# A change to a kernel

A Trainium2 kernel in raw Bass. Each change is traced through the code before it is run; then its result is given, and at the end why.

## The inputs

From the reference program:

~~~python
kernel_name = 'mk_xattn_seq_d2_seqx_r8_81db83'
~~~

The reference program's inputs, by name, type and shape:

~~~text
x: float32 [64, 64, 256]
ctx_2048: float32 [64, 64, 256]
mask_1x1xSxS2_fc1: float32 [1, 1, 64, 64]
mask_Bx1xSxS2_ff1: float32 [64, 1, 64, 64]
L0_xattn_ln1_s: float32 [256]
L0_xattn_ln1_b: float32 [256]
L0_xattn_w_qkv: float32 [256, 768]
L0_xattn_b_qkv: float32 [768]
L0_xattn_w_ao: float32 [256, 256]
L0_xattn_b_ao: float32 [256]
L0_xattn_ln2_s: float32 [256]
L0_xattn_ln2_b: float32 [256]
L0_xattn_w_q: float32 [256, 256]
L0_xattn_b_q: float32 [256]
L0_xattn_w_kv: float32 [256, 512]
L0_xattn_b_kv: float32 [512]
L0_xattn_w_co: float32 [256, 256]
L0_xattn_b_co: float32 [256]
L0_xattn_ln3_s: float32 [256]
L0_xattn_ln3_b: float32 [256]
L0_xattn_w1: float32 [256, 1024]
L0_xattn_b1: float32 [1024]
L0_xattn_w2: float32 [1024, 256]
L0_xattn_b2: float32 [256]
L1_xattn_ln1_w: float32 [256]
L1_xattn_ln1_b: float32 [256]
L1_xattn_ln2_w: float32 [256]
L1_xattn_ln2_b: float32 [256]
L1_xattn_maa_x: float32 [256]
L1_xattn_maa_w1: float32 [256, 160]
L1_xattn_maa_w2: float32 [5, 32, 256]
L1_xattn_maa_stack: float32 [1, 5, 256]
L1_xattn_time_decay: float32 [256]
L1_xattn_td_w1: float32 [256, 64]
L1_xattn_td_w2: float32 [64, 256]
L1_xattn_u: float32 [32, 8, 1]
L1_xattn_Wr: float32 [256, 256]
L1_xattn_Wk: float32 [256, 256]
L1_xattn_Wv: float32 [256, 256]
L1_xattn_Wg: float32 [256, 256]
L1_xattn_Wo: float32 [256, 256]
L1_xattn_gn_w: float32 [256]
L1_xattn_gn_b: float32 [256]
L1_xattn_ffn_maa_k: float32 [256]
L1_xattn_ffn_maa_r: float32 [256]
L1_xattn_Wfk: float32 [256, 256]
L1_xattn_Wfr: float32 [256, 256]
L1_xattn_Wfv: float32 [256, 256]
~~~

## The kernel

This version passes the check below. Parts that the changes do not touch are left out, as marked.

~~~python
import concourse.bass as bass
from concourse import mybir
from contextlib import ExitStack
import numpy as np
FP32 = mybir.dt.float32
ALU = mybir.AluOpType
ACT = mybir.ActivationFunctionType
AX = mybir.AxisListType
B, S, C = 64, 64, 256
P = 128
HALVES = C // P
TILES = B * S // P
# ... lines 13 to 22 left out
RH, RS = 32, 8
HPH = RH // HALVES
DM, DD, NMIX = 32, 64, 5
COLS = {}
for _name, _n in (("ln1_s", 2), ("ln1_b", 2), ("b_q_self", 2), ("b_k_self", 2), ("b_v_self", 2),
# ... lines 28 to 32 left out
    COLS[_name] = (sum(n for _, n in COLS.values()), _n)
NCOLS = sum(n for _, n in COLS.values())
# ... lines 35 to 40 left out
def semaphores(nc, ctx, *names):
    return [ctx.enter_context(nc.semaphore(n)) for n in names]
def col(core, name, i):
    return core.cols[:, COLS[name][0] + i:COLS[name][0] + i + 1]
def load_phase(core, dram):
    nc = core.nc
    whole = {name: (core.weights[name][:, :], dram[name]) for name in (*FIRST_WEIGHTS, *SECOND_WEIGHTS)}
    bias_rows = [(core.rows[:, n, :], dram["rows"][n:n + 1, :].partition_broadcast(P)) for n in range(3)]
    loads = {
        "self": [(core.cols[:, :], dram["cols"]), (core.ident[:, :], dram["ident"]), whole["w_qkv"],
                 (core.parity[:, :], dram["parity"]), (core.self_mask[:, :], dram["self_mask"]), *bias_rows,
                 whole["w_ao"]],
# ... lines 53 to 62 stand in the diff
        [prepared] = semaphores(nc, ctx, "prepared")
        x_loaded = semaphores(nc, ctx, *(f"x_part{i}_loaded" for i in range(parts)))
        block = ctx.enter_context(nc.Block())
        n = TILES // parts
        @block.sync
        def _(sp):
# ... lines 69 to 77 stand in the diff
                act.dma_start(dst, src).then_inc(core.loaded["self"], 16)
        @block.gpsimd
        def _(pool):
            nc.gpsimd.memset(core.vpad[:, :, :], 0.0).then_inc(prepared, 1)
            nc.gpsimd.memset(core.eps[:, :], EPS).then_inc(prepared, 1)
            nc.gpsimd.memset(core.k_heads[:, :, :, :], 0.0).then_inc(prepared, 1)
            pool.wait_ge(prepared, 3)
            for e in range(2):
                for b in range(BPT):
                    a = b * PW + 2 * HD + e
                    nc.gpsimd.memset(core.vpad[e * S:(e + 1) * S, :, a:a + 1], 1.0).then_inc(prepared, 1)
            pool.wait_ge(prepared, 7)
        @block.vector
        def _(dve):
            for i in range(parts):
                dve.wait_ge(x_loaded[i], 16)
# ... lines 94 to 99 stand in the diff
        step, var_ready, std_ready = semaphores(nc, ctx, f"{name}_step", f"{name}_var_ready", f"{name}_std_ready")
        block = ctx.enter_context(nc.Block())
        st = core.stats[:, :].rearrange("p (t s) -> p t s", s=6)
        mean_even, m2_even, mean_odd, m2_odd = (st[:, :, i] for i in (1, 2, 4, 5))
        a, b, c = (core.norm_tmp[:, i, :] for i in range(3))
        if phase:
            @block.sync
            def _(sp):
                sp.wait_ge(core.loaded[phase], core.load_counts[phase])
        @block.vector
        def _(dve):
            nc.vector.tensor_tensor(a, m2_even, m2_odd, ALU.add)
            nc.vector.tensor_tensor(b, mean_even, mean_odd, ALU.subtract)
            nc.vector.tensor_tensor(core.neg_mean[:, :], mean_even, mean_odd, ALU.add).then_inc(step, 1)
            dve.wait_ge(step, 1)
            nc.vector.tensor_tensor(b, b, b, ALU.mult).then_inc(step, 1)
            dve.wait_ge(step, 2)
            nc.vector.tensor_scalar(b, b, 0.25, None, ALU.mult).then_inc(step, 1)
            dve.wait_ge(step, 3)
            nc.vector.scalar_tensor_tensor(out=c, in0=a, scalar=1.0 / C, in1=b, op0=ALU.mult,
                                           op1=ALU.add).then_inc(var_ready, 1)
            dve.wait_ge(std_ready, 1)
            nc.vector.reciprocal(core.rstd[:, :], a).then_inc(step, 1)
            dve.wait_ge(step, 4)
            nc.vector.scalar_tensor_tensor(out=core.neg_mean[:, :], in0=core.neg_mean[:, :], scalar=-0.5,
                                           in1=core.rstd[:, :], op0=ALU.mult, op1=ALU.mult)
        @block.scalar
        def _(act):
            act.wait_ge(var_ready, 1)
            nc.scalar.activation(a, c, ACT.Sqrt, bias=core.eps[:, :]).then_inc(std_ready, 1)
def attention_phase(core, cross):
    nc = core.nc
    kind = "cross" if cross else "self"
    n = int(cross)
    ln_s, ln_b = ("ln2_s", "ln2_b") if cross else ("ln1_s", "ln1_b")
    wq, q0 = (core.w["w_q"], 0) if cross else (core.w["w_qkv"], 0)
    wk, k0 = (core.w["w_kv"], 0) if cross else (core.w["w_qkv"], C)
    wv, v0 = (core.w["w_kv"], C) if cross else (core.w["w_qkv"], 2 * C)
    wo = core.w["w_co"] if cross else core.w["w_ao"]
    with ExitStack() as ctx:
        def sb(name, shape):
            return ctx.enter_context(nc.sbuf_tensor(f"{kind}_{name}", shape, FP32))
# ... lines 142 to 153 left out
        encT = sb("encT", [P, HALVES, P]) if cross else None
        kvT = encT if cross else lnT
        tr, qk, vv, proj = (core.banks[i] for i in (0, 1, 2, 7))
        tr, trh = tr[:, 0:C], tr[:, C:2 * C]
# ... lines 158 to 163 left out
        [prepared] = semaphores(nc, ctx, f"{kind}_prepared")
        (xn_ready, xnT_ready, ln_ready, qk_ready, v_ready, q_copied, v_copied, scores_ready, masked, biased, max_ready,
         shifted, probs_ready, probsT_ready, probsT_copied, out_ready, recip_ready, heads_ready, headsT_ready,
         headsT_copied, proj_ready, x_ready, bias_added, enc_loaded, k_copied, k_spread_pool,
         k_spread_act) = semaphores(nc, ctx, *(f"{kind}_{s}" for s in names))
        block = ctx.enter_context(nc.Block())
        def there(t):
            return not isinstance(t, int) or t < TILES
        if cross:
            @block.sync
            def _(sp):
                def load(t):
                    sp.dma_start(encT[:, :, :], core.dram["enc"][:, :, ds(t, P)]).then_inc(enc_loaded, 16)
                load(0)
# ... lines 178 to 183 stand in the diff
                last = eng.tensor_tensor(
                    k_heads[rows, :, 2 * g:2 * g + 2, :],
                    kT[rows, :, :].unsqueeze(2).to_broadcast([32, HALVES * BPT, 2, S]),
                    core.parity[rows, :].unsqueeze(1).unsqueeze(3).to_broadcast([32, HALVES * BPT, 2, S]), ALU.mult)
            return last
        @block.gpsimd
        def _(pool):
            def add_bias(t):
                pool.wait_ge(xn_ready, t + 1)
                if later(t):
                    pool.wait_ge(k_spread_pool, t)
                xt = core.x[:, ds(t, C)]
                nc.gpsimd.tensor_tensor(xt, xt, core.rows[:, n, :], ALU.add).then_inc(bias_added, 1)
            def spread(t):
                pool.wait_ge(bias_added, t + 1)
                pool.wait_ge(k_copied, t + 1)
                spread_keys(nc.gpsimd, POOL_GROUPS).then_inc(k_spread_pool, 1)
            add_bias(0)
            spread(0)
            with pool.Fori(1, TILES) as t:
                add_bias(t)
                spread(t)
        @block.tensor
        def _(pe):
            def transpose_in(t):
# ... lines 209 to 213 left out
                for half in range(HALVES):
                    last = nc.tensor.transpose(tr[:, half * P:(half + 1) * P], xn[:, half * P:(half + 1) * P],
                                               core.ident[:, :])
                last.then_inc(xnT_ready, 1)
            def project_qk(t):
                pe.wait_ge(ln_ready, t + 1)
                if cross:
                    pe.wait_ge(enc_loaded, 16 * t + 16)
                for dst, w, c0, src in ((0, wq, q0, lnT), (HALVES, wk, k0, kvT)):
                    for half in range(HALVES):
                        for kb in range(HALVES):
                            last = nc.tensor.matmul(
                                qk[:, (dst + half) * P:(dst + half + 1) * P],
                                w[:, kb, c0 + half * P:c0 + (half + 1) * P], src[:, kb, :],
                                start=(kb == 0), stop=(kb == HALVES - 1))
                last.then_inc(qk_ready, 1)
            def project_v(t):
                if later(t):
                    pe.wait_ge(v_copied, t)
                for kb in range(HALVES):
                    last = nc.tensor.matmul(vv[:, 0:C], kvT[:, kb, :], wv[:, kb, v0:v0 + C],
                                            start=(kb == 0), stop=(kb == HALVES - 1))
# ... lines 236 to 276 left out
            def project_out(t):
# ... lines 278 to 280 left out
                for kb in range(HALVES):
                    last = nc.tensor.matmul(proj[:, 0:C], headsT[:, kb, :], wo[:, kb, :],
                                            start=(kb == 0), stop=(kb == HALVES - 1))
# ... lines 284 to 316 left out
        def _(act):
# ... lines 318 to 347 left out
            def spread(t, g):
                act.wait_ge(k_copied, t + 1)
                rows = slice(32 * g, 32 * (g + 1))
# ... lines 351 to 410 left out
            act.wait_ge(prepared, 1)
# ... lines 412 to 428 left out
        def _(dve):
# ... lines 430 to 452 left out
            def divide(t):
                dve.wait_ge(out_ready, t + 1)
                for b in range(BPT):
                    rows = slice(b * S, (b + 1) * S)
# ... lines 457 to 462 left out
                for b in range(BPT):
                    rows = slice(b * S, (b + 1) * S)
# ... lines 465 to 485 left out
            nc.vector.tensor_scalar_mul(core.q_bias[:, n, :], core.cols[:, b_q:b_q + 2], HD ** -0.5).then_inc(prepared, 1)
            mask, bias = (core.cross_mask, core.cross_bias) if cross else (core.self_mask, core.self_bias)
            nc.vector.tensor_scalar(bias[:, :], mask[:, :], -1.0, MASKED, ALU.add, ALU.mult).then_inc(prepared, 1)
            dve.wait_ge(prepared, 2)
# ... lines 490 to 496 left out
def gelu_phase(core):
    nc = core.nc
    n4 = 4
    runs, hidden = TILES // n4, F1 // P
    w1, w2 = core.w["w1"], core.w["w2"]
    with ExitStack() as ctx:
        def sb(name, shape):
            return ctx.enter_context(nc.sbuf_tensor(f"gelu_{name}", shape, FP32))
# ... lines 505 to 507 left out
        tr = core.banks[0:2]
# ... lines 509 to 511 left out
        (xn_ready, xnT_ready, ln_ready, up_ready, gelu_ready, down_ready, x_ready,
         bias_added) = semaphores(nc, ctx, *(f"gelu_{s}" for s in names))
        block = ctx.enter_context(nc.Block())
        @block.gpsimd
        def _(pool):
            with pool.Fori(0, runs) as s:
                pool.wait_ge(xn_ready, s + 1)
                xs = core.x[:, ds(s, n4 * C)].rearrange("p (j c) -> p j c", j=n4)
                nc.gpsimd.tensor_tensor(xs, xs, core.rows[:, 2, :].unsqueeze(1).to_broadcast([P, n4, C]),
                                        ALU.add).then_inc(bias_added, 1)
        @block.tensor
        def _(pe):
            def transpose(s):
# ... lines 525 to 527 left out
                for half in range(HALVES):
                    for j in range(n4):
                        last = nc.tensor.transpose(tr[half][:, j * P:(j + 1) * P],
                                                   xn[:, j, half * P:(half + 1) * P], core.ident[:, :])
                last.then_inc(xnT_ready, 1)
            def up(s):
                pe.wait_ge(ln_ready, s + 1)
                for h in range(hidden):
                    if h >= len(up_banks) or later(s):
                        pe.wait_ge(gelu_ready, s * hidden + h + 1 - len(up_banks))
                    for kb in range(HALVES):
                        last = nc.tensor.matmul(up_banks[h % len(up_banks)], w1[:, kb, h * P:(h + 1) * P],
                                                lnT[:, kb, :], start=(kb == 0), stop=(kb == HALVES - 1))
                    last.then_inc(up_ready, 1)
            def down(s):
# ... lines 543 to 545 left out
                for j in range(n4):
                    for h in range(hidden):
                        last = nc.tensor.matmul(down_banks[j // 2][:, (j % 2) * C:(j % 2 + 1) * C],
                                                hT[:, h, j * P:(j + 1) * P], w2[:, h, :],
# ... lines 550 to 562 left out
        @block.scalar
        def _(act):
            def copy_in(s):
                act.wait_ge(xnT_ready, s + 1)
                for half in range(HALVES):
                    last = nc.scalar.activation(lnT[:, half, :], tr[half], ACT.Identity,
                                                scale=col(core, "ln3_s", half), bias=col(core, "ln3_b", half))
                last.then_inc(ln_ready, 1)
            def gelus(s):
                if later(s):
                    act.wait_ge(down_ready, 2 * s)
                for h in range(hidden):
                    act.wait_ge(up_ready, s * hidden + h + 1)
                    nc.scalar.activation(hT[:, h, :], up_banks[h % len(up_banks)], ACT.Gelu_apprx_tanh,
                                         bias=col(core, "b1", h)).then_inc(gelu_ready, 1)
            copy_in(0)
            gelus(0)
            copy_in(1)
            with act.Fori(1, runs - 1) as s:
                gelus(s)
                copy_in(s + 1)
            gelus(runs - 1)
        @block.vector
        def _(dve):
            def normalise(s):
                if later(s):
                    dve.wait_ge(xnT_ready, s)
                for j in range(n4):
                    t = s * n4 + j
                    last = nc.vector.tensor_scalar(xn[:, j, :], core.x[:, ds(t, C)], core.rstd[:, ds(t, 1)],
                                                   core.neg_mean[:, ds(t, 1)], ALU.mult, ALU.add)
                last.then_inc(xn_ready, 1)
            def add_residual(s):
                for j in range(n4):
                    t = s * n4 + j
                    if j % 2 == 0:
                        dve.wait_ge(down_ready, 2 * s + j // 2 + 1)
                    if j == 0:
                        dve.wait_ge(bias_added, s + 1)
                    xt = core.x[:, ds(t, C)]
                    nc.vector.tensor_tensor(xt, down_banks[j // 2][:, (j % 2) * C:(j % 2 + 1) * C], xt,
                                            ALU.add).then_inc(x_ready, 1)
                for j in range(n4):
                    t = s * n4 + j
                    dve.wait_ge(x_ready, t + 1)
                    nc.vector.bn_stats(core.stats[:, ds(t, 6)], core.x[:, ds(t, C)])
            normalise(0)
            normalise(1)
            add_residual(0)
            with dve.Fori(1, runs - 1) as s:
                normalise(s + 1)
                add_residual(s)
            add_residual(runs - 1)
MIX = (1, 0, 3, 2, 4)
NW, NK, NR, NV, NG = range(NMIX)
CH = 2
RT = CH * P
# ... lines 620 to 629 left out
def recurrence_phase(core):
    nc = core.nc
    w = core.w
    with ExitStack() as ctx:
        def sb(name, shape):
            return ctx.enter_context(nc.sbuf_tensor(f"rec_{name}", shape, FP32))
        xn = sb("xn", [P, CH, C])
# ... lines 637 to 646 stand in the diff
        rT = sb("rT", [P, 2, HALVES, RT])
        vT = sb("vT", [P, 2, HALVES, RT])
        wT = sb("wT", [P, 2, HALVES * RB, S])
        bonus = sb("bonus", [P, HALVES, RT])
# ... lines 651 to 654 left out
        o_sq = sb("o_sq", [P, CH * C])
        mean = sb("mean", [P, CH * RH])
        tr, small = core.banks[0], core.banks[1]
        mix_banks, proj_banks = core.banks[2:4], core.banks[4:6]
        v_bank, o_bank = core.banks[6], core.banks[7]
        names = ("xn_ready xnT_ready xa_ready u_ready sx_ready xin_ready mixer_ready mixer_tanh mix_ready mixed_ready "
                 "xm_ready decay_ready decay_tanh proj_ready copied gate_ready gate_done decay_expd w_ready oT_ready "
                 "bonus_ready bonus_sum_ready vj_ready kv_ready slot_ready scanned read_ready pool_read_ready summed "
                 "o_bonus o_ready mean_ready o_stored sq_ready var_stored").split()
        sem = dict(zip(names, semaphores(nc, ctx, *(f"rec_{n}" for n in names))))
        (xn_ready, xnT_ready, xa_ready, u_ready, sx_ready, xin_ready, mixer_ready, mixer_tanh, mix_ready, mixed_ready,
         xm_ready, decay_ready, decay_tanh, proj_ready, copied, gate_ready, gate_done, decay_expd, w_ready, oT_ready,
         bonus_ready, bonus_sum_ready, vj_ready, kv_ready, slot_ready, scanned, read_ready, pool_read_ready, summed,
         o_bonus, o_ready, mean_ready, o_stored, sq_ready, var_stored) = (sem[n] for n in names)
        block = ctx.enter_context(nc.Block())
        def bodies(eng, body):
# ... lines 671 to 677 left out
        @block.gpsimd
        def _(pool):
# ... lines 680 to 694 left out
            def mix(s, m):
# ... lines 696 to 698 left out
                nc.gpsimd.tensor_tensor(
                    xm[:, m % 2, :, :].rearrange("p h (b t) -> p (h b) t", t=S),
                    mixed[:, m % 2, :, :].rearrange("p h (b t) -> p (h b) t", t=S),
                    xa[:, :, :, 1:S + 1].rearrange("p h b t -> p (h b) t"), ALU.add).then_inc(xm_ready, 1)
            def read(s, u, n):
                pool.wait_ge(scanned, s * GROUPS_R + n + 1)
                half, _ = group(n)
# ... lines 706 to 708 left out
            def body(s, u, more, _):
# ... lines 710 to 721 left out
        @block.tensor
        def _(pe):
            def transpose(s):
# ... lines 725 to 727 left out
                for half in range(HALVES):
                    for c in range(CH):
                        a = half * RT + c * P
                        last = nc.tensor.transpose(tr[:, a:a + P], xn[:, c, half * P:(half + 1) * P], core.ident[:, :])
                last.then_inc(xnT_ready, 1)
            def mixer(s):
                pe.wait_ge(xin_ready, s + 1)
                if later(s - 2):
                    pe.wait_ge(o_stored, s - 2)
                for kb in range(HALVES):
# ... lines 738 to 745 stand in the diff
                    pe.wait_ge(mixer_tanh, s + 1)
# ... lines 747 to 757 stand in the diff
                if m == NW:
                    pe.wait_ge(xa_ready, s + 1)
# ... lines 760 to 767 stand in the diff
                bank = proj_banks[m % 2]
                if later(s) and m == NK:
                    pe.wait_ge(copied, s * 3)
# ... lines 771 to 774 left out
                for half in range(HALVES):
                    for kb in range(HALVES):
                        last = nc.tensor.matmul(bank[:, half * RT:(half + 1) * RT], w[name][:, kb, half * P:(half + 1) * P],
                                                xm[:, m % 2, kb, :], start=(kb == 0), stop=(kb == HALVES - 1))
                last.then_inc(proj_ready, 1)
# ... lines 780 to 787 stand in the diff
                pe.wait_ge(u_ready, 1)
                if more:
                    pe.wait_ge(xa_ready, s + 2)
                else:
                    pe.wait_ge(decay_expd, s + 1)
                for half in range(HALVES):
                    last = nc.tensor.matmul(tr[:, 0:RT], u_sum[:, half, :], bonus[:, half, :],
                                            start=(half == 0), stop=(half == HALVES - 1))
                last.then_inc(bonus_sum_ready, 1)
            def transpose_out(s, tanhs):
                pe.wait_ge(o_ready, s + 1)
                pe.wait_ge(mixer_tanh, tanhs)
                for c in range(CH):
                    for jq in range(HALVES):
                        a = c * C + jq * P
                        last = nc.tensor.transpose(small[:, a:a + P], o[:, jq * RT + c * P:jq * RT + (c + 1) * P],
# ... lines 804 to 816 left out
            def sum_heads(s, q):
# ... lines 818 to 825 left out
                for jl in range(JQ):
                    rows = slice(jl * RH, (jl + 1) * RH)
                    states = st[:, q * JQ // JG + jl // JG, jl % JG, :, :].rearrange("p b t -> p (b t)")
                    last = nc.tensor.matmul(o_bank[rows, jq * RT:(jq + 1) * RT], core.head_sum[:, half, 0:RH], states,
# ... lines 830 to 870 left out
        @block.scalar
        def _(act):
            def normalise(s):
                if later(s):
                    act.wait_ge(xnT_ready, s)
                for c in range(CH):
                    t = s * CH + c
# ... lines 878 to 880 left out
            def copy_in(s):
# ... lines 882 to 884 left out
                for half in range(HALVES):
                    last = nc.scalar.activation(xa[:, half, :, 1:S + 1],
                                                tr[:, half * RT:(half + 1) * RT].rearrange("p (b t) -> p b t", t=S),
                                                ACT.Identity, scale=col(core, "r_ln1_w", half),
                                                bias=col(core, "r_ln1_b", half))
                last = nc.scalar.activation(xa[:, :, :, 0], core.state_rows[:, 1, :, ds(s, RB)], ACT.Copy)
                last.then_inc(xa_ready, 1)
# ... lines 892 to 903 stand in the diff
                    nc.scalar.activation(kT[:, u, :, :, :].rearrange("p h b t -> p (h b t)"), bank,
                                         ACT.Copy).then_inc(copied, 1)
                else:
                    dst = rT if m == NR else vT
                    nc.scalar.activation(dst[:, u, :, :].rearrange("p h t -> p (h t)"), bank, ACT.Copy).then_inc(copied, 1)
            def decay(s, u):
                act.wait_ge(decay_ready, s + 1)
                for half in range(HALVES):
                    last = nc.scalar.activation(decay_exp[:, half * RB:(half + 1) * RB, :].rearrange("p b t -> p (b t)"),
                                                tr[:, half * RT:(half + 1) * RT], ACT.Exp,
# ... lines 914 to 917 left out
            def square(s):
# ... lines 919 to 921 left out
                nc.scalar.activation(o_sq[:, :], core.o[:, ds(s, CH * C)], ACT.Square).then_inc(sq_ready, 1)
# ... lines 923 to 938 left out
                elif later(s - 1):
                    square(s - 2)
                if more2:
                    copy_in(s + 2)
            normalise(0)
            copy_in(0)
            normalise(1)
            mixer(0)
            projections(0, 0, 0)
            copy_in(1)
            bodies(act, body)
            square(RUNS - 2)
            square(RUNS - 1)
        @block.vector
        def _(dve):
            def mixer_input(s):
# ... lines 955 to 957 left out
                for half in range(HALVES):
                    last = nc.vector.scalar_tensor_tensor(
                        out=xin[:, half, :].rearrange("p (b t) -> p b t", t=S), in0=sx[:, half, :, :],
                        scalar=col(core, "maa_x", half), in1=xa[:, half, :, 1:S + 1], op0=ALU.mult, op1=ALU.add)
                last.then_inc(xin_ready, 1)
            def mix(s, m):
# ... lines 964 to 966 left out
                for half in range(HALVES):
                    last = nc.vector.scalar_tensor_tensor(
                        out=mixed[:, m % 2, half, :], in0=mix_banks[m % 2][:, half * RT:(half + 1) * RT],
# ... lines 970 to 1002 left out
            def add_bonus(s, u):
                dve.wait_ge(bonus_sum_ready, s + 1)
                nc.vector.tensor_tensor(bonus_v[:, :, :], vT[:, u, :, :],
                                        tr[:, 0:RT].unsqueeze(1).to_broadcast([P, HALVES, RT]),
# ... lines 1007 to 1014 left out
            def centre(s):
                dve.wait_ge(oT_ready, s + 1)
                nc.vector.tensor_reduce(out=mean[:, :].rearrange("p (c h) -> p c h", c=CH),
                                        in_=small.rearrange("p (c j h) -> p c h j", c=CH, j=RS),
                                        op=ALU.add, axis=AX.X).then_inc(mean_ready, 1)
                dve.wait_ge(mean_ready, s + 1)
                for c in range(CH):
                    last = nc.vector.scalar_tensor_tensor(
                        out=core.o[:, ds(s * CH + c, C)].rearrange("p (j h) -> p j h", j=RS),
                        in0=mean[:, c * RH:(c + 1) * RH].unsqueeze(1).to_broadcast([P, RS, RH]), scalar=-1.0 / RS,
                        in1=small[:, c * C:(c + 1) * C].rearrange("p (j h) -> p j h", j=RS), op0=ALU.mult, op1=ALU.add)
                last.then_inc(o_stored, 1)
            def sum_squares(s):
                dve.wait_ge(sq_ready, s + 1)
                nc.vector.tensor_reduce(out=core.var[:, ds(s, CH * RH)].rearrange("p (c h) -> p c h", c=CH),
                                        in_=o_sq[:, :].rearrange("p (c j h) -> p c h j", c=CH, j=RS),
                                        op=ALU.add, axis=AX.X).then_inc(var_stored, 1)
            def body(s, u, more, more2):
                if later(s):
                    add_up(s - 1)
                for n in range(GROUPS_R):
# ... lines 1036 to 1041 left out
                        mix(s + 1, n - 2)
                    if n == 1:
                        gate(s)
                    if n == 6 and later(s - 1):
                        sum_squares(s - 2)
                    if n == 7 and later(s):
                        centre(s - 1)
            nc.vector.memset(wT[:, :, :, 0], 0.0)
            for half in range(HALVES):
                last = nc.vector.tensor_scalar(u_sum[:, half, :], core.head_sum[:, half, :], col(core, "u", half), None,
                                               ALU.mult)
            last.then_inc(u_ready, 1)
            mixer_input(0)
            for m in range(NMIX):
# ... lines 1056 to 1071 left out
def gate_phase(core):
    nc = core.nc
    with ExitStack() as ctx:
        def sb(name, shape):
            return ctx.enter_context(nc.sbuf_tensor(f"gate_{name}", shape, FP32))
        rstd = sb("rstd", [P, TILES * RH])
        on = sb("on", [P, 2, CH * C])
        onT = sb("onT", [P, 2, HALVES * RT])
        yT = sb("yT", [P, 2, HALVES * RT])
        tr, proj = core.banks[0:2], core.banks[2:4]
        (std_ready, rstd_ready, on_ready, onT_ready, onT_copied, y_ready, proj_ready, x_ready) = semaphores(
            nc, ctx, *(f"gate_{s}" for s in ("std_ready", "rstd_ready", "on_ready", "onT_ready", "onT_copied",
                                             "y_ready", "proj_ready", "x_ready")))
        block = ctx.enter_context(nc.Block())
        @block.gpsimd
        def _(pool):
            def scale(s, u):
                pool.wait_ge(rstd_ready, s + 1)
                if later(s - 1):
                    pool.wait_ge(onT_ready, s - 1)
                heads = rstd[:, ds(s, CH * RH)].rearrange("p (c h) -> p c h", c=CH)
                nc.gpsimd.tensor_tensor(on[:, u, :].rearrange("p (c j h) -> p c j h", c=CH, j=RS),
                                        core.o[:, ds(s, CH * C)].rearrange("p (c j h) -> p c j h", c=CH, j=RS),
                                        heads.unsqueeze(2).to_broadcast([P, CH, RS, RH]), ALU.mult).then_inc(on_ready, 1)
            run_pairs(pool, scale)
        @block.tensor
        def _(pe):
            def transpose(s, u):
                pe.wait_ge(on_ready, s + 1)
                if later(s - 1):
                    pe.wait_ge(onT_copied, s - 1)
                for half in range(HALVES):
                    for c in range(CH):
                        a = half * RT + c * P
                        last = nc.tensor.transpose(tr[u][:, a:a + P], on[:, u, c * C + half * P:c * C + (half + 1) * P],
                                                   core.ident[:, :])
                last.then_inc(onT_ready, 1)
            def project(s, u):
                pe.wait_ge(y_ready, s + 1)
                if later(s - 1):
                    pe.wait_ge(x_ready, s - 1)
                for c in range(CH):
                    for kb in range(HALVES):
                        a = kb * RT + c * P
                        last = nc.tensor.matmul(proj[u][:, c * C:(c + 1) * C], yT[:, u, a:a + P], core.w["WoT"][:, kb, :],
                                                start=(kb == 0), stop=(kb == HALVES - 1))
                last.then_inc(proj_ready, 1)
            def body(s, u):
                if run_there(s + 2):
                    transpose(s + 2, u)
                project(s, u)
            transpose(0, 0)
            transpose(1, 1)
            run_pairs(pe, body)
        @block.scalar
        def _(act):
            def copy(s, u):
                act.wait_ge(onT_ready, s + 1)
                if later(s - 1):
                    act.wait_ge(y_ready, s - 1)
                for half in range(HALVES):
                    last = nc.scalar.activation(onT[:, u, half * RT:(half + 1) * RT],
                                                tr[u][:, half * RT:(half + 1) * RT],
                                                ACT.Identity, scale=col(core, "gn_w", half), bias=col(core, "gn_b", half))
                last.then_inc(onT_copied, 1)
            nc.scalar.activation(rstd[:, :], core.var[:, :], ACT.Sqrt, scale=1.0 / RS,
                                 bias=core.eps[:, :]).then_inc(std_ready, 1)
            run_pairs(act, copy)
        @block.vector
        def _(dve):
            def invert(s):
                std = rstd[:, ds(s, CH * RH)]
# ... lines 1144 to 1151 left out
            def add_residual(s, u):
                dve.wait_ge(proj_ready, s + 1)
                xs = core.x[:, ds(s, CH * C)]
                nc.vector.tensor_tensor(xs, proj[u], xs, ALU.add).then_inc(x_ready, 1)
            def make_stats(s):
                dve.wait_ge(x_ready, s + 1)
                for c in range(CH):
                    t = s * CH + c
# ... lines 1160 to 1176 left out
def channel_phase(core, out):
    nc = core.nc
    w = core.w
    with ExitStack() as ctx:
        def sb(name, shape):
            return ctx.enter_context(nc.sbuf_tensor(f"ch_{name}", shape, FP32))
# ... lines 1183 to 1189 left out
        tr, key, recept, value = (core.banks[2 * i:2 * i + 2] for i in range(4))
        names = ("xn_ready xnT_ready xc_ready first_slot sx_ready mixed_ready key_ready relu_ready kk_ready recept_ready "
                 "rr_ready value_ready rv_ready out_ready stored").split()
        (xn_ready, xnT_ready, xc_ready, first_slot, sx_ready, mixed_ready, key_ready, relu_ready, kk_ready, recept_ready,
         rr_ready, value_ready, rv_ready, out_ready, stored) = semaphores(nc, ctx, *(f"ch_{n}" for n in names))
        block = ctx.enter_context(nc.Block())
        @block.sync
        def _(sp):
            with sp.Fori(0, RUNS) as s:
                sp.wait_ge(out_ready, s + 1)
                sp.dma_start(out[:, ds(s, CH * C)], core.x[:, ds(s, CH * C)]).then_inc(stored, 16)
            sp.wait_ge(stored, 16 * RUNS)
        @block.gpsimd
        def _(pool):
            def square(s, u):
                pool.wait_ge(relu_ready, s + 1)
                if later(s):
                    pool.wait_ge(kk_ready, s)
                if later(s - 1):
                    pool.wait_ge(value_ready, s - 1)
                nc.gpsimd.tensor_tensor(kk[:, u, :], relu[:, u, :], relu[:, u, :], ALU.mult).then_inc(kk_ready, 1)
            run_pairs(pool, square)
        @block.tensor
        def _(pe):
# ... lines 1214 to 1233 left out
            def receptances(s, u):
                if later(s - 1):
                    pe.wait_ge(rr_ready, s - 1)
                for c in range(CH):
                    for kb in range(HALVES):
                        last = nc.tensor.matmul(recept[u][:, c * C:(c + 1) * C], xr[:, u, kb, c * P:(c + 1) * P],
                                                w["WfrT"][:, kb, :], start=(kb == 0), stop=(kb == HALVES - 1))
                last.then_inc(recept_ready, 1)
            def values(s, u):
# ... lines 1243 to 1245 left out
                for c in range(CH):
                    for kb in range(HALVES):
                        a = kb * RT + c * P
                        last = nc.tensor.matmul(value[u][:, c * C:(c + 1) * C], kk[:, u, a:a + P],
                                                w["WfvT"][:, kb, :], start=(kb == 0), stop=(kb == HALVES - 1))
# ... lines 1251 to 1264 left out
        @block.scalar
        def _(act):
            def copy_in(s, u):
                act.wait_ge(xnT_ready, s + 1)
                if later(s - 1):
                    act.wait_ge(mixed_ready, s - 1)
                for half in range(HALVES):
                    last = nc.scalar.activation(xc[:, u, half, :, 1:S + 1],
                                                tr[u][:, half * RT:(half + 1) * RT].rearrange("p (b t) -> p b t", t=S),
                                                ACT.Identity, scale=col(core, "r_ln2_w", half),
                                                bias=col(core, "r_ln2_b", half))
                last.then_inc(xc_ready, 1)
            def nonlinear(s, u):
                act.wait_ge(key_ready, s + 1)
                if later(s - 1):
                    act.wait_ge(kk_ready, s - 1)
                nc.scalar.activation(relu[:, u, :], key[u], ACT.Relu).then_inc(relu_ready, 1)
                act.wait_ge(recept_ready, s + 1)
                if later(s - 1):
                    act.wait_ge(out_ready, s - 1)
                nc.scalar.activation(rr[:, u, :], recept[u], ACT.Sigmoid).then_inc(rr_ready, 1)
            def body(s, u):
                if run_there(s + 2):
                    copy_in(s + 2, u)
                if run_there(s + 1):
                    nonlinear(s + 1, 1 - u)
            copy_in(0, 0)
            copy_in(1, 1)
            nonlinear(0, 0)
            run_pairs(act, body)
        @block.vector
        def _(dve):
            def normalise(s, u):
                if later(s - 1):
                    dve.wait_ge(xnT_ready, s - 1)
                for c in range(CH):
                    t = s * CH + c
# ... lines 1302 to 1304 left out
            def shift(s, u):
                nc.vector.tensor_copy(xc[:, u, :, :, 0], core.state_rows[:, 0, :, ds(s, RB)]).then_inc(first_slot, 1)
# ... lines 1307 to 1316 left out
                for half in range(HALVES):
                    for dst, name in ((xk, "ffn_maa_k"), (xr, "ffn_maa_r")):
                        last = nc.vector.scalar_tensor_tensor(
                            out=dst[:, u, half, :].rearrange("p (b t) -> p b t", t=S), in0=sx[:, half, :, :],
                            scalar=col(core, name, half), in1=xc[:, u, half, :, 1:S + 1], op0=ALU.mult, op1=ALU.add)
                last.then_inc(mixed_ready, 1)
            def finish(s, u):
# ... lines 1324 to 1327 left out
                xs = core.x[:, ds(s, CH * C)]
# ... lines 1329 to 1343 left out
FIRST_WEIGHTS = {"w_qkv": (2, 3 * C), "w_ao": (2, C), "w_q": (2, C), "w_kv": (2, 2 * C), "w_co": (2, C),
                 "w1": (2, F1), "w2": (8, C)}
SECOND_WEIGHTS = {"maa_w1": (2, NMIX * DM), "td_w1": (2, DD), "WrT": (2, C), "WkT": (2, C), "WvT": (2, C),
                  "WgT": (2, C), "WoT": (2, C), "WfkT": (2, C), "WfrT": (2, C), "WfvT": (2, C)}
def build(nc, dram, out):
    core = Core()
    core.nc, core.dram = nc, dram
    with ExitStack() as ctx:
        def sb(name, shape, scope=ctx):
            return scope.enter_context(nc.sbuf_tensor(name, shape, FP32))
        def weights(table, scope):
            for k, (kb, n) in table.items():
                core.weights[k] = sb(k, [P, kb * n], scope)
                core.w[k] = core.weights[k][:, :].rearrange("p (k n) -> p k n", k=kb)
        core.weights, core.w = {}, {}
        core.x = sb("x", [P, TILES * C])
        core.cols = sb("cols", [P, NCOLS])
        core.ident = sb("ident", [P, P])
        core.stats = sb("stats", [P, TILES * 6])
        core.norm_tmp = sb("norm_tmp", [P, 3, TILES])
        core.neg_mean = sb("neg_mean", [P, TILES])
        core.rstd = sb("rstd", [P, TILES])
        core.eps = sb("eps", [P, 1])
        core.psum = ctx.enter_context(nc.psum_tensor("psum", [P, 8 * 512], FP32))
# ... lines 1368 to 1375 stand in the diff
        phases = ("self", "cross", "gelu", "recurrent")
        core.loaded = dict(zip(phases, semaphores(nc, ctx, *(f"{phase}_weights_loaded" for phase in phases))))
        with ExitStack() as first:
            core.rows = sb("rows", [P, 3, C], first)
# ... lines 1380 to 1388 left out
            load_phase(core, dram)
            norm_phase(core, "norm1", "self")
            attention_phase(core, False)
            norm_phase(core, "norm2", "cross")
            attention_phase(core, True)
            norm_phase(core, "norm3", "gelu")
            gelu_phase(core)
        core.o = sb("o", [P, TILES * C])
        core.gate = sb("gate", [P, TILES * C])
        core.var = sb("var", [P, TILES * RH])
        norm_phase(core, "norm4", "recurrent")
# ... lines 1400 to 1403 left out
def lay_out(inputs):
# ... lines 1405 to 1410 left out
    def rows(w):
# ... lines 1412 to 1422 left out
    ctx = a["ctx_2048"]
    p = np.arange(P)
    out = {
        "x": rows(a["x"].reshape(B * S, C)),
        "cols": np.ascontiguousarray(np.concatenate([per_channel(vectors[k]) for k in COLS], axis=1)),
        "rows": np.ascontiguousarray(np.stack([a[L0 + "b_ao"], a[L0 + "b_co"], a[L0 + "b2"]])),
        "enc": np.ascontiguousarray(ctx.reshape(B * S, HALVES, P).transpose(2, 1, 0)),
        "cross_mask": rows(a["mask_Bx1xSxS2_ff1"].reshape(B * S, S)),
# ... lines 1431 to 1439 left out
    out["maa_w2"] = np.ascontiguousarray(a[L1 + "maa_w2"].reshape(NMIX * DM, C))
    out["td_w2"] = np.ascontiguousarray(a[L1 + "td_w2"])
    out["state_rows"] = np.ascontiguousarray(ctx[:, 0:2, :].reshape(B, 2, HALVES, P).transpose(3, 1, 2, 0))
    out["state0"] = np.ascontiguousarray(
        ctx[:, 2:2 + RS, :].reshape(B, HALVES, P, RS).transpose(2, 1, 3, 0).reshape(P, HALVES * RS, B))
    for k in FIRST_WEIGHTS:
        out[k] = rows(a[L0 + k])
    for k in SECOND_WEIGHTS:
# ... lines 1448 to 1450 left out
        out[k] = rows(by_value_column(w.T) if k == "WoT" else w.T) if k[0] == "W" else rows(w)
    return out
def kernel(**inputs):
# ... lines 1454 to 1457 left out
    dram = {k: nc.dram_tensor(f"in_{k}", v.shape, mybir.dt.from_np(v.dtype), kind="ExternalInput").ap()
            for k, v in arrays.items()}
    out = nc.dram_tensor("out", [P, TILES * C], FP32, kind="ExternalOutput").ap()
    build(nc, dram, out)
    result = run_bass_kernel_spmd(nc, [{f"in_{k}": v for k, v in arrays.items()}], core_ids=[0]).results[0]["out"]
    return np.ascontiguousarray(result.reshape(P, TILES, C).transpose(1, 0, 2).reshape(B, S, C))
~~~

## The check

Each version is built for the chip and then run in the instruction-level simulator with its race detector on. The run must end, and the outputs must be finite and agree with the reference within bounds. A version can fail by a data race, a semaphore race, a deadlock, NaN or inf, wrong values, a read of memory that it has not written, or a refusal by the build. The simulator fills memory that was never written with NaN and refuses most reads of bytes that still belong to an earlier tile.

## Change 1, to the kernel above

~~~diff
--- before.py
+++ after.py
@@ -53,10 +53,11 @@
         "cross": [(core.cross_mask[:, :], dram["cross_mask"]), whole["w_q"], whole["w_kv"], whole["w_co"]],
         "gelu": [whole["w1"], whole["w2"]],
         "recurrent": [(core.head_sum[:, :, :], dram["head_sum"]), (core.spread[:, :, :], dram["spread"]),
-                      (core.maa_w2a[:, :], dram["maa_w2"][0:P, :]), (core.maa_w2b[:, :], dram["maa_w2"][P:P + DM, :]),
-                      (core.td_w2[:, :], dram["td_w2"]), (core.state_rows[:, :, :, :], dram["state_rows"]),
+                      (core.maa_w2a[:, :], dram["maa_w2"][0:P, :]), *[(core.maa_w2b[c * DD:c * DD + DM, :], dram["maa_w2"][P:P + DM, :]) for c in range(CH)],
+                      *[(core.td_w2[c * DD:(c + 1) * DD, :], dram["td_w2"]) for c in range(CH)], (core.state_rows[:, :, :, :], dram["state_rows"]),
                       (core.state0[:, :, :], dram["state0"])] + [whole[name] for name in SECOND_WEIGHTS],
     }
+    core.loads = loads
     core.load_counts = {phase: 16 * len(group) for phase, group in loads.items()}
     with ExitStack() as ctx:
         parts = 4
@@ -69,9 +70,6 @@
             for i in range(parts):
                 cols = slice(i * n * C, (i + 1) * n * C)
                 sp.dma_start(core.x[:, cols], dram["x"][:, cols]).then_inc(x_loaded[i], 16)
-            for phase in ("cross", "gelu", "recurrent"):
-                for dst, src in loads[phase]:
-                    sp.dma_start(dst, src).then_inc(core.loaded[phase], 16)
         @block.scalar
         def _(act):
             for dst, src in loads["self"]:
@@ -94,6 +92,10 @@
                 with dve.Fori(i * n // 4, (i + 1) * n // 4) as r:
                     for j in range(4):
                         nc.vector.bn_stats(core.stats[:, ds(4 * r + j, 6)], core.x[:, ds(4 * r + j, C)])
+def load_later(core, sp):
+    for phase in ("cross", "gelu", "recurrent"):
+        for dst, src in core.loads[phase]:
+            sp.dma_start(dst, src).then_inc(core.loaded[phase], 16)
 def norm_phase(core, name, phase=None):
     nc = core.nc
     with ExitStack() as ctx:
@@ -178,6 +180,10 @@
                 with sp.Fori(1, TILES) as t:
                     sp.wait_ge(v_ready, t)
                     load(t)
+        else:
+            @block.sync
+            def _(sp):
+                load_later(core, sp)
         def spread_keys(eng, groups):
             for g in groups:
                 rows = slice(32 * g, 32 * (g + 1))
@@ -637,10 +643,11 @@
         xa = sb("xa", [P, HALVES, RB, S + 1])
         sx = sb("sx", [P, HALVES, RB, S])
         xin = sb("xin", [P, HALVES, RT])
-        mixer_a, mixer_b = sb("mixer_a", [P, RT]), sb("mixer_b", [DM, RT])
+        mixer_a = sb("mixer_a", [P, RT])
+        mixer_b = sb("mixer_b", [P, P])
         mixed = sb("mixed", [P, 2, HALVES, RT])
         xm = sb("xm", [P, 2, HALVES, RT])
-        decay_in = sb("decay_in", [DD, RT])
+        decay_in = sb("decay_in", [P, P])
         decay_exp = sb("decay_exp", [P, HALVES * RB, S])
         gate_tanh = sb("gate_tanh", [P, HALVES * RT])
         kT = sb("kT", [P, 2, HALVES, RB, S])
@@ -738,8 +745,9 @@
                     nc.tensor.matmul(small[:, 0:RT], w["maa_w1"][:, kb, 0:P], xin[:, kb, :],
                                      start=(kb == 0), stop=(kb == HALVES - 1))
                 for kb in range(HALVES):
-                    last = nc.tensor.matmul(small[0:DM, RT:2 * RT], w["maa_w1"][:, kb, P:P + DM], xin[:, kb, :],
-                                            start=(kb == 0), stop=(kb == HALVES - 1))
+                    for c in range(CH):
+                        last = nc.tensor.matmul(small[c * DD:c * DD + DM, RT:RT + P], w["maa_w1"][:, kb, P:P + DM],
+                                                xin[:, kb, c * P:(c + 1) * P], start=(kb == 0), stop=(kb == HALVES - 1))
                 last.then_inc(mixer_ready, 1)
             def mix(s, m):
                 if m == 0:
@@ -747,11 +755,17 @@
                 if later(s) or m >= 2:
                     pe.wait_ge(mixed_ready, s * NMIX + m - 1)
                 f = MIX[m]
-                rows = slice(f * DM, (f + 1) * DM) if f < 4 else slice(0, DM)
-                w2, x = (core.maa_w2a, mixer_a) if f < 4 else (core.maa_w2b, mixer_b)
-                for half in range(HALVES):
-                    last = nc.tensor.matmul(mix_banks[m % 2][:, half * RT:(half + 1) * RT],
-                                            w2[rows, half * P:(half + 1) * P], x[rows, :], start=True, stop=True)
+                for half in range(HALVES):
+                    out = mix_banks[m % 2][:, half * RT:(half + 1) * RT]
+                    if f < 4:
+                        rows = slice(f * DM, (f + 1) * DM)
+                        last = nc.tensor.matmul(out, core.maa_w2a[rows, half * P:(half + 1) * P], mixer_a[rows, :],
+                                                start=True, stop=True)
+                        continue
+                    for c in range(CH):
+                        rows = slice(c * DD, c * DD + DM)
+                        last = nc.tensor.matmul(out[:, c * P:(c + 1) * P], core.maa_w2b[rows, half * P:(half + 1) * P],
+                                                mixer_b[rows, :], start=True, stop=True)
                 last.then_inc(mix_ready, 1)
             def project(s, m):
                 pe.wait_ge(xm_ready, s * NMIX + m + 1)
@@ -760,8 +774,10 @@
                     if later(s):
                         pe.wait_ge(o_bonus, s)
                     for kb in range(HALVES):
-                        last = nc.tensor.matmul(tr[0:DD, 0:RT], w["td_w1"][:, kb, :], xm[:, m % 2, kb, :],
-                                                start=(kb == 0), stop=(kb == HALVES - 1))
+                        for c in range(CH):
+                            last = nc.tensor.matmul(tr[c * DD:(c + 1) * DD, 0:P], w["td_w1"][:, kb, :],
+                                                    xm[:, m % 2, kb, c * P:(c + 1) * P],
+                                                    start=(kb == 0), stop=(kb == HALVES - 1))
                     last.then_inc(proj_ready, 1)
                     return
                 name = {NK: "WkT", NR: "WrT", NV: "WvT", NG: "WgT"}[m]
@@ -780,8 +796,11 @@
             def decay(s):
                 pe.wait_ge(decay_tanh, s + 1)
                 for half in range(HALVES):
-                    last = nc.tensor.matmul(tr[:, half * RT:(half + 1) * RT],
-                                            core.td_w2[:, half * P:(half + 1) * P], decay_in[:, :], start=True, stop=True)
+                    for c in range(CH):
+                        rows = slice(c * DD, (c + 1) * DD)
+                        a = half * RT + c * P
+                        last = nc.tensor.matmul(tr[:, a:a + P], core.td_w2[rows, half * P:(half + 1) * P],
+                                                decay_in[rows, :], start=True, stop=True)
                 last.then_inc(decay_ready, 1)
             def bonus_sums(s, more):
                 pe.wait_ge(bonus_ready, s + 1)
@@ -892,12 +911,15 @@
             def mixer(s):
                 act.wait_ge(mixer_ready, s + 1)
                 nc.scalar.activation(mixer_a[:, :], small[:, 0:RT], ACT.Tanh)
-                nc.scalar.activation(mixer_b[:, :], small[0:DM, RT:2 * RT], ACT.Tanh).then_inc(mixer_tanh, 1)
+                for c in range(CH):
+                    rows = slice(c * DD, c * DD + DM)
+                    last = nc.scalar.activation(mixer_b[rows, :], small[rows, RT:RT + P], ACT.Tanh)
+                last.then_inc(mixer_tanh, 1)
             def copy(s, u, m):
                 act.wait_ge(proj_ready, s * NMIX + m + 1)
                 bank = proj_banks[m % 2]
                 if m == NW:
-                    nc.scalar.activation(decay_in[:, :], tr[0:DD, 0:RT], ACT.Tanh).then_inc(decay_tanh, 1)
+                    nc.scalar.activation(decay_in[:, :], tr[:, 0:P], ACT.Tanh).then_inc(decay_tanh, 1)
                 elif m == NG:
                     nc.scalar.activation(gate_tanh[:, :], bank, ACT.Tanh, scale=0.5).then_inc(gate_ready, 1)
                 elif m == NK:
@@ -1368,8 +1390,8 @@
         core.banks = [core.psum[:, i * 512:(i + 1) * 512] for i in range(8)]
         core.head_sum = sb("head_sum", [P, HALVES, P])
         core.spread = sb("spread", [P, RS, P])
-        core.maa_w2a, core.maa_w2b = sb("maa_w2a", [P, C]), sb("maa_w2b", [DM, C])
-        core.td_w2 = sb("td_w2", [DD, C])
+        core.maa_w2a, core.maa_w2b = sb("maa_w2a", [P, C]), sb("maa_w2b", [P, C])
+        core.td_w2 = sb("td_w2", [P, C])
         core.state_rows = sb("state_rows", [P, 2, HALVES, B])
         core.state0 = sb("state0", [P, HALVES * RS, B])
         weights(SECOND_WEIGHTS, ctx)
~~~

### Trace

1. The hunks in order.
- Load table: `maa_w2b` and `td_w2` each get two DMAs (c = 0, 1) at partitions 0 and 64; `core.loads` is stored.
- The sync block of `load_phase` drops the "cross", "gelu" and "recurrent" DMAs.
- New `load_later(core, sp)` issues the same lists on the same semaphores.
- The self attention phase gets a sync block that calls it.
- `mixer_b` goes from [32, 256] to [128, 128], and `decay_in` from [64, 256] to [128, 128].
- PE `mixer`: bank 1, rows 0:32 and 64:96, columns 256:384.
- PE `mix`, f = 4: two row blocks, bank 2.
- PE `project`, NW: bank 0, rows 0:64 and 64:128, columns 0:128.
- PE `decay`: four matmuls into bank 0 from rows 0:64 and 64:128.
- ACT `mixer` makes two small reads; ACT `copy` reads `tr[:, 0:P]`.
- `build`: `maa_w2b` and `td_w2` become [128, 256].

2. Load counts. `core.load_counts = {phase: 16 * len(group) ...}` is computed from the lengthened lists, so "recurrent" grows by 32 along with its two extra DMAs. `sp.wait_ge(core.loaded[phase], core.load_counts[phase])` asks for the full total, and the Trainium skill's page on DMA says only the full increment means that everything has landed. Sources are `maa_w2[128:160]` (160 rows exist) and all 64 rows of `td_w2`. Destinations 0:32, 64:96 and 0:64, 64:128 fit [128, 256]. `CH` is defined lower in the module, but the list is evaluated when `load_phase` is called. The counts agree.

3. Does a later issue leave any reader too early? "self" loads stay on ACT in `load_phase`. The first named reader of the "cross" group is behind `norm_phase(core, "norm2", "cross")`, and self attention comes before that call. "gelu" and "recurrent" are waited for in norm3 and norm4. Self attention uses `w_qkv`, `w_ao`, `self_mask`, `parity`, `rows`, `cols` and `ident`, none of which is in the moved lists. The moved destinations belong to scopes that outlive self attention. The other sync block of `attention_phase` is under `if cross`, so the two are alternatives. This closes.

4. SBUF space. `mixer_b` was 256 * 4 = 1024 bytes per partition and is now 512; `decay_in` likewise. `maa_w2b` and `td_w2` keep 1024 bytes each, since fewer partitions reserve the same bytes. The total falls by 1 KiB.

5. PE `mixer`. After the 128-row group on columns 0:256 is complete, the order is kb0 c0 (start), kb0 c1 (start), kb1 c0 (stop), kb1 c1 (stop). Does the c1 start clear the bits of c0's open group? c0 writes rows 0:32, quadrant 0; c1 writes rows 64:96, quadrant 2. The Trainium skill's PSUM page limits the clear to the bank times the written quadrants, so kb1 c0 still accumulates. The operands are 128x32 and 128x128 and the output is 32x128. Both use the full K, so they differ only in column tile, which may share a bank. This is sound.

6. ACT `mixer`. It reads `small[0:32, 256:384]` and `small[64:96, 256:384]`, exactly the bytes PE wrote, and writes the same rows of `mixer_b`. The increment is on the last ACTIVATE, on a strict FIFO engine, behind `act.wait_ge(mixer_ready, s + 1)`. Rows 32:64 and 96:128 of `mixer_b` stay unwritten; PE reads only `slice(c * DD, c * DD + DM)`, which is 0:32 and 64:96. No NaN is read.

7. PE `mix`. MIX = (1, 0, 3, 2, 4), so f = 4 occurs at m = 4, bank `mix_banks[0]`. For m = 0..3 both halves come from one row block (rows 32:64, 0:32, 96:128, 64:96), and the next use of the same bank is behind `pe.wait_ge(mixed_ready, s * NMIX + m - 1)`. At m = 4 the sequence is:
- half 0, c 0: stationary rows 0:32, output columns 0:128;
- half 0, c 1: stationary rows 64:96, output columns 128:256;
- half 1, c 0: rows 0:32, columns 256:384;
- half 1, c 1: rows 64:96, columns 384:512.
All four write all 128 partitions of one 2 KiB bank. The values are right: c selects tokens c*128 onward both in `mixer_b` and in the output. Is queue order enough between c 0 and c 1? They have K = 32 at row tiles 0 and 64, so they target disjoint row groups.

8. The Trainium skill's PSUM page says that different row tiles cannot access the same bank at the same time, that software must separate them, and that two TensorE writes from different row tiles of one tiling mode into one bank and quadrant raise `PSUM_COLLISION`. Its TensorE page has such matmuls start about 4 ns apart while each streams for much longer. No `wait_ge` stands between c 0 and c 1; the only increment is `last.then_inc(mix_ready, 1)` at the end. The columns are disjoint, but a collision goes by bank and quadrant. In-order completion does not keep the streams apart in time. The suspicion stands.

9. PE `project`, NW. c 0 writes rows 0:64 (quadrants 0, 1) and c 1 writes 64:128 (quadrants 2, 3), with K = 128. The starts clear separate quadrants and the kb = 1 matmuls accumulate correctly. Rows 64:128 of `tr` are newly written; their earlier reader is `add_bonus`, and `pe.wait_ge(o_bonus, s)` for later s stands before the write. ACT then writes all of `decay_in` from `tr[:, 0:P]`, every byte of which is written. This closes.

10. PE `decay`. Behind `decay_tanh` there are four matmuls with K = 64. At s = 0, half 0: rows 0:64 go to `tr[:, 0:128]`, then rows 64:128 go to `tr[:, 128:256]`; half 1 repeats at 256 and 384. At a middle s and the last run it is the same. Bank 0 gets adjacent writes from row tiles 0 and 64 over all four quadrants, again without a wait. This is the fault of step 8 a second time, in every run. Each matmul is its own start/stop group, so written-bits and values are otherwise right: `td_w2` holds the same 64 rows twice, and ACT's Exp reads all 512 columns after `decay_ready`.

11. Reuse of `decay_in` and `mixer_b`. ACT overwrites them only after `proj_ready` or `mixer_ready`; `mixer_b`'s closing order depends partly on left-out body lines. The full-width `mixer_a` is written at the same place, so no new ordering is visible.

12. Weighing. Loads, counts, coverage, shapes and accumulation all close. What remains is the unordered pair of row tiles in one bank, in `mix` at m = 4 and in `decay`. `mix` needs the NG input and `decay` the NW projection; which comes first lies in left-out lines, but both are the same kind of conflict. The forecast is a PSUM bank conflict between concurrent TensorE writes. The uncertainty is whether the race detector treats two TensorE instructions on different row tiles as unordered; if it goes by queue order alone, the arithmetic is right and the version passes.

Verdict before the run: it fails with a data race (chance of passing: 42 in 100).

### Result

The version failed with a data race.

~~~text
PsumBankConflict: PSUM bank conflict (core 0): PE WRITE(psum) and the earlier PE WRITE(psum) both use PSUM bank 2, partitions 0-31, and nothing orders them: the earlier instruction is PE instruction #2783 and engine PE is only synchronized with PE instructions through #2772. PSUM collision: two Tensor Engine matmuls from different row tiles (stationary operands at SBUF partitions 0 and 64, tiling mode 32x128) write the same PSUM bank quadrant (partitions 0-127 and 0-127) without ordering. The PE array runs different row tiles of one tiling mode concurrently; on trn2 this is NRT error 1004 (PSUM_COLLISION) at 4 or more fp32 columns per matmul and silently wrong sums at 1-2 columns.
Prior Instruction I-3106 :  PE Matmult wait:S[rec_mixed_ready]>=3 out=[dt.float32@psum_set+1024:[[4096, 128], [1, 128]]] in=[dt.float32@rec_mixer_b_set:[[128, 32], [1, 128]], dt.float32@maa_w2b_set:[[256, 32], [1, 128]]] start_tensor_calc=True stop_tensor_calc=True tile_size=(32, 128) tile_position=(0, 0) 
Current Instruction I-3107 :  PE Matmult out=[dt.float32@psum_set+1152:[[4096, 128], [1, 128]]] in=[dt.float32@rec_mixer_b_set+8192:[[128, 32], [1, 128]], dt.float32@maa_w2b_set+16384:[[256, 32], [1, 128]]] start_tensor_calc=True stop_tensor_calc=True tile_size=(32, 128) tile_position=(64, 0) 
~~~

## Trying a fix

Step 8: I-3106 and I-3107 are the f = 4 matmuls of `mix`, tiles (0, 0) and (64, 0), in bank 2, with PE synchronized only through #2772. Step 10's `decay` repeats it in bank 0. A completion wait must separate the row tiles in both.

~~~diff
--- before.py
+++ after.py
@@ -674,4 +674,5 @@
          bonus_ready, bonus_sum_ready, vj_ready, kv_ready, slot_ready, scanned, read_ready, pool_read_ready, summed,
          o_bonus, o_ready, mean_ready, o_stored, sq_ready, var_stored) = (sem[n] for n in names)
+        mix_tile_done, decay_tile_done = semaphores(nc, ctx, "rec_mix_tile_done", "rec_decay_tile_done")
         block = ctx.enter_context(nc.Block())
         def bodies(eng, body):
@@ -756,12 +757,15 @@
                     pe.wait_ge(mixed_ready, s * NMIX + m - 1)
                 f = MIX[m]
-                for half in range(HALVES):
-                    out = mix_banks[m % 2][:, half * RT:(half + 1) * RT]
-                    if f < 4:
-                        rows = slice(f * DM, (f + 1) * DM)
-                        last = nc.tensor.matmul(out, core.maa_w2a[rows, half * P:(half + 1) * P], mixer_a[rows, :],
-                                                start=True, stop=True)
-                        continue
-                    for c in range(CH):
+                for c in range(CH if f == 4 else 1):
+                    if c:
+                        last.then_inc(mix_tile_done, 1)
+                        pe.wait_ge(mix_tile_done, s + 1)
+                    for half in range(HALVES):
+                        out = mix_banks[m % 2][:, half * RT:(half + 1) * RT]
+                        if f < 4:
+                            rows = slice(f * DM, (f + 1) * DM)
+                            last = nc.tensor.matmul(out, core.maa_w2a[rows, half * P:(half + 1) * P], mixer_a[rows, :],
+                                                    start=True, stop=True)
+                            continue
                         rows = slice(c * DD, c * DD + DM)
                         last = nc.tensor.matmul(out[:, c * P:(c + 1) * P], core.maa_w2b[rows, half * P:(half + 1) * P],
@@ -796,6 +800,9 @@
             def decay(s):
                 pe.wait_ge(decay_tanh, s + 1)
-                for half in range(HALVES):
-                    for c in range(CH):
+                for c in range(CH):
+                    if c:
+                        last.then_inc(decay_tile_done, 1)
+                        pe.wait_ge(decay_tile_done, s + 1)
+                    for half in range(HALVES):
                         rows = slice(c * DD, (c + 1) * DD)
                         a = half * RT + c * P
~~~

Both halves of row tile 0 now complete before row tile 64 starts, in `mix` and in `decay`. Each new semaphore rises once per run, so `s + 1` is the exact count, and no later increment can precede its wait. Outputs and columns are unchanged. The risks are two more semaphores and a conflict further on, such as between adjacent users of bank 0 in left-out body lines; the surrounding waits make that unlikely. Chance of passing: 88 in 100.

The patched version passed the check.

The pass confirms that a completion wait between the row tiles orders them for the detector; the patched version was not run on a chip. It cures the fault, since the waits count finished matmuls. The try says that a completion wait "must" separate the row tiles, which is too strict: row tiles that write different PSUM banks do not collide and need no such wait. It gives up the overlap of the row tiles in `mix` at f = 4 and in `decay`, and keeps the split operands and moved loads. The `decay` hunk was not tested alone, so its need is not proven by a run.

## Why change 1 failed

The deciding rule is the one on the PSUM page that step 8 cites: TensorE writes from different row tiles of one tiling mode into one bank and quadrant have to be kept apart by software, and disjoint columns do not do that. Before the change, f = 4 and `decay` each read a single row block, so every matmul of the group came from one row tile. A chip would be harmed: the page measured error 1004 at 4 or more fp32 columns, and here there are 128.

The trace in hindsight. The forecast was right; step 8 decided it, with step 7 giving bank, rows and columns. Step 9 is incomplete in "their earlier reader is `add_bonus`": `copy_in` and ACT `decay` also read all 128 rows of `tr`, and at s = 0 no `add_bonus` comes before the write. The printed `pe.wait_ge(xa_ready, s + 1)` covers `copy_in`; what orders ACT `decay` before the next NW write rests partly on left-out body lines. Step 12 is false in "`mix` needs the NG input": `mix` at m = 4 reads `mixer_b` and helps to make that input.

Step 3's claim about scopes rests partly on left-out allocation lines, and step 11 on left-out body lines. The failing run settles step 12's doubt: queue order is not enough for the detector. Step 10's second conflict was never reported by a run; the patched version orders it too, by `decay_tile_done`.

To carry over. When TensorE matmuls run on different row tiles, check that no two unordered ones write the same PSUM bank and quadrant; disjoint columns and queue order do not separate them.
